# A change to a kernel

A Trainium2 kernel in raw Bass. Each change is traced through the code before it is run; then its result is given, and at the end why.

## The inputs

From the reference program:

~~~python
kernel_name = 'mk_xattn_ffn_d2_seqx_r4_2d2a1c'
~~~

The reference program's inputs, by name, type and shape:

~~~text
x: float32 [8, 256, 256]
ctx_1024: float32 [8, 256, 256]
L0_xattn_igate_w: float32 [8, 768]
L0_xattn_igate_b: float32 [8]
L0_xattn_fgate_w: float32 [8, 768]
L0_xattn_fgate_b: float32 [8]
L0_xattn_norm_w: float32 [256]
L0_ffn_Wg: float32 [256, 32]
L0_ffn_W1: float32 [32, 256, 128]
L0_ffn_W2: float32 [32, 128, 256]
L0_ffn_W3: float32 [32, 256, 128]
L0_ffn_Ws1: float32 [256, 256]
L0_ffn_Ws2: float32 [256, 256]
L0_ffn_Ws3: float32 [256, 256]
L1_xattn_pe: float32 [512, 64]
L1_xattn_W_in: float32 [256, 256]
L1_xattn_b_in: float32 [256]
L1_xattn_g_ln: float32 [256]
L1_xattn_beta_ln: float32 [256]
L1_xattn_Wp1: float32 [64, 320]
L1_xattn_bp1: float32 [320]
L1_xattn_Wp2: float32 [320, 256]
L1_xattn_bp2: float32 [256]
L1_xattn_a: float32 [1]
L1_xattn_g1: float32 [256]
L1_xattn_be1: float32 [256]
L1_xattn_W1a: float32 [256, 512]
L1_xattn_b1a: float32 [512]
L1_xattn_W1b: float32 [512, 256]
L1_xattn_b1b: float32 [256]
L1_xattn_g2: float32 [256]
L1_xattn_be2: float32 [256]
L1_xattn_W2a: float32 [256, 512]
L1_xattn_b2a: float32 [512]
L1_xattn_W2b: float32 [512, 256]
L1_xattn_b2b: float32 [256]
L1_ffn_w_router: float32 [256, 8]
L1_ffn_w_gating: float32 [256, 8]
L1_ffn_w_gate: float32 [8, 256, 1024]
L1_ffn_w_up: float32 [8, 256, 1024]
L1_ffn_w_down: float32 [8, 1024, 256]
~~~

## The kernel

This version passes the check below. Parts that the changes do not touch are left out, as marked.

~~~python
import concourse.bass as bass
from concourse import mybir
from contextlib import ExitStack
F32 = mybir.dt.float32
F32R = mybir.dt.float32r
BF16 = mybir.dt.bfloat16
U32 = mybir.dt.uint32
I32 = mybir.dt.int32
ALU = mybir.AluOpType
ACT = mybir.ActivationFunctionType
AXX = mybir.AxisListType.X
P = 128
B, SEQ, D = 8, 256, 256
NT = B * SEQ // P
# ... lines 15 to 19 left out
BLK = 512
UW = 3 * BLK
EPS = 1e-5
ARENA = 212800 // 64 * 64
U_FA, U_FB, U_L1 = 1, 3, 5
N_L1 = 32
TILES = B * SEQ * TOPK // P + E0
PAIRS = TILES // 2
EW = 3 * D
RING = 6
SLOT = (3, 4, 5, 0, 1, 2)
FAR = float(1 << 20)
U8 = 8
PLAIN = 32
M_FA = 4
# ... lines 35 to 41 stand in the diff
        base = (nc.sbuf_base + 63) // 64 * 64
        ctx.enter_context(nc.sbuf_tensor("arena", [P, ARENA], mybir.dt.uint8))
        top = [base]
        start, end = {}, {}
        def at(name, shape, dt=F32, off=None):
            n = 2 if dt == BF16 else 4
            for s in shape[1:]:
                n *= s
            n = (n + 63) // 64 * 64
            if off is None:
                off = top[0]
                top[0] += n
            start[name], end[name] = off, off + n
            return nc.alloc_sbuf_tensor_at(name, shape, dt, offset=off)
        x = at("x", [P, NT, D])
        dcw = at("dcw", [P, NT, D])
        ya = at("ya", [P, NT, D])
        xn = at("xn", [P, NT, D])
        xTH = at("xTH", [P, 2, NT * P], F32R)
        xTL = at("xTL", [P, 2, NT * P], F32R)
        wS = at("wS", [P, 2, UW])
        wH = at("wH", [P, 2, UW], F32R)
        wL = at("wL", [P, 2, UW], F32R)
        sg = at("sg", [P, 2, 512])
        hF = at("hF", [P, 2, 512])
        hH = at("hH", [P, 2, 512], F32R)
        hL = at("hL", [P, 2, 512], F32R)
        tF = at("tF", [P, 2, 512])
        ident = at("ident", [P, P])
        bcv = at("bcv", [P, 7, D])
        cols = at("cols", [P, 19])
        sc0 = at("sc0", [P, NT, E0])
        sc1 = at("sc1", [P, NT, E0])
        sc2 = at("sc2", [P, NT, E0])
# ... lines 76 to 79 left out
        mv = at("mv", [P, NT, 2])
# ... lines 81 to 95 left out
        wk = at("wk", [P, NT, TOPK])
        idS = at("idS", [P, NT, TOPK], U32)
        idG = at("idG", [P, NT, TOPK], U32)
# ... lines 99 to 102 left out
        tri = at("tri", [P, 2, P], BF16)
# ... lines 104 to 124 left out
        eS = at("eS", [P, 3, EW])
# ... lines 126 to 144 left out
        hC = at("hC", [P, B, 512], F32, start["xn"])
        xnA = at("xnA", [P, 4, D], F32, start["xn"])
        xnB = at("xnB", [P, 4, D], F32, end["xnA"])
        xnL = at("xnL", [P, 4, D], F32, end["xnB"])
        rawA = at("rawA", [P, 2, 2, BLK], F32, start["xTL"])
        fH = at("fH", [P, 2, 2, BLK], F32R, start["eS"])
        fL0 = at("fL0", [P, 2, BLK], F32R, end["xnL"])
        fL1 = at("fL1", [P, 2, BLK], F32R, start["sg"])
        bT = at("bT", [P, 2, D], F32R, start["bcv"])
# ... lines 154 to 168 stand in the diff
        xl = at("xl", [P, 4, 2, D], F32, start["ya"])
        yo = at("yo", [P, 4, 2, D], F32, end["xl"])
        rhH = at("rhH", [P, 2, 2, P], F32R, start["sg"])
        rhL = at("rhL", [P, 2, 2, P], F32R, end["rhH"])
        rs_ = at("rs_", [P, 2, 2, P], F32, start["hF"])
        rh = at("rh", [P, 2, 2, P], F32, end["rs_"])
        cmpt = at("cmpt", [1, TILES, E0], F32, start["dcw"])
        upf = at("upf", [1, PAIRS + 4], F32, end["cmpt"])
        downf = at("downf", [1, PAIRS + 4], F32, end["upf"])
        downw = at("downw", [1, PAIRS + 4], I32, end["downf"])
        lgT = at("lgT", [E0, NT * P], F32, start["vext"])
        yg = at("yg", [P, 4, TOPK, D], F32, start["vext"])
        assert end["yg"] <= end["vext"]
        zn = at("zn", [P, B, 2, D], F32, start["ya"])
# ... lines 183 to 205 left out
        ps = ctx.enter_context(nc.psum_tensor("ps", [P, 8, 512], F32))
        def sem(name):
            return ctx.enter_context(nc.semaphore(name))
# ... lines 209 to 212 left out
        first_loaded = sem("first_loaded")
        inverse_loaded = sem("inverse_loaded")
        filter_moved = sem("filter_moved")
        stage_loaded = [sem("stage0_loaded"), sem("stage1_loaded")]
# ... lines 217 to 267 left out
        xT_copied = sem("xT_copied")
        xT_high = sem("xT_high")
        xT_low = sem("xT_low")
# ... lines 271 to 274 left out
        shifted_done = sem("shifted_done")
        exp_done = sem("exp_done")
        chosen_done = sem("chosen_done")
# ... lines 278 to 287 stand in the diff
        counts_read = sem("counts_read")
        slots_done = sem("slots_done")
        table_done = sem("table_done")
# ... lines 291 to 303 left out
        tM_done = sem("tM_done")
        tHT_done = sem("tHT_done")
        tH_high = sem("tH_high")
# ... lines 307 to 313 stand in the diff
        up_done = sem("up_done")
        silu_done = sem("silu_done")
        mul_done = sem("mul_done")
# ... lines 317 to 320 left out
        evac_done = sem("evac_done")
        block = ctx.enter_context(nc.Block())
        def wait(eng, s, value):
            if not (isinstance(value, int) and value <= 0):
                eng.wait_ge(s, value)
# ... lines 326 to 328 left out
            elif value > 0:
                eng.wait_ge(shared_low, value)
        def pairs_done(k):
# ... lines 332 to 337 stand in the diff
        @block.sync
        def _(sp):
            xv = dram["x"].rearrange("b (h p) d -> p (b h) d", p=P)
            cv = dram["ctx"].rearrange("b (h p) d -> p (b h) d", p=P)
            sp.dma_start(ident[:, :], dram["ident"]).then_inc(const_loaded, 16)
            sp.dma_start(x[:, :, :], xv).then_inc(x_loaded, 16)
            sp.dma_start(cx[:, :, :], cv).then_inc(ctx_loaded, 16)
            for t, n in ((gwt, "gw"), (gbias, "gbias"), (maskT, "maskT"), (bcv, "bcv"), (cols, "cols"), (iot, "iot"), (tilen, "tilen"),
                         (tri, "tri"), (wg0, "wg0"), (wg1, "wg1"), (alog, "alog"), (nl, "nl")):
                sp.dma_start(t[tuple(slice(None) for _ in t.shape)], dram[n]).then_inc(const_loaded, 16)
            def load(u, slot, src, plain=False):
                wait(sp, w_low, u - 1)
                sp.dma_start(blocks(wS, slot, plain), src.rearrange("p (a c) -> p a c", c=BLK)).then_inc(stage_loaded[slot], 16)
            sp.wait_ge(zero_done, 1)
            zv = xs_d.rearrange("(a p c) d -> a p (c d)", p=P, c=UW // D)
            for a in range(TILES * D // UW):
                sp.dma_start(zv[a], qM[:, 6:12, :].rearrange("p i c -> p (i c)")).then_inc(zeros_stored, 16)
            sp.wait_ge(gates_done, 1)
            sp.wait_ge(vext_done, 1)
            for t, n in ((FZ, "fz"), (FW, "fw"), (Win, "win"), (peT, "pet"), (Wp1, "wp1"), (Wp2, "wp2")):
                sp.dma_start(t[tuple(slice(None) for _ in t.shape)], dram[n]).then_inc(conv_loaded, 16)
            sp.wait_ge(pv_done, B * NH)
            sp.dma_start(GI[:, :, :], dram["gi"]).then_inc(inverse_loaded, 16)
            sp.wait_ge(zlin_done, B)
            sp.dma_start(sS[:, :], dram["w0"][0]).then_inc(stage_loaded[0], 16)
            sp.wait_ge(zeros_stored, 16 * (TILES * D // UW))
            sp.wait_ge(filter_moved, 1)
            sp.wait_ge(up_done, 8)
            for i in range(2):
                sp.dma_start(rawA[:, i, :, :], dram["wab"][i].rearrange("p (a c) -> p a c", c=BLK)).then_inc(first_loaded, 16)
            for e in range(E0):
                wait(sp, ew_ready, e - 2)
                sp.dma_start(eS[:, e % 3, :], dram["wr"][e]).then_inc(estage_loaded[e % 3], 16)
# ... lines 371 to 376 stand in the diff
            ov = out_d.rearrange("b (h p) d -> p (b h) d", p=P)
            for g in range(4):
                sp.wait_ge(evac_done, 4 * (M_L1 + 4 * N_L1) - 16 + 4 * (g + 1))
                sp.dma_start(ov[:, 4 * g:4 * g + 4, :], x[:, 4 * g:4 * g + 4, :]).then_inc(out_stored, 16)
            sp.wait_ge(out_stored, 64)
        @block.vector
        def _(dve):
            steps = [0]
            def link(ins):
                steps[0] += 1
                ins.then_inc(dve_step, 1)
                dve.wait_ge(dve_step, steps[0])
            lns = [0]
            def layernorm(src, dst, counted=False, between=None):
# ... lines 391 to 397 left out
                dve.tensor_scalar(ve[:, :], mv[:, :, 1], EPS, None, ALU.add).then_inc(var_done, 1)
# ... lines 399 to 412 left out
            def statistics(src, g):
                for n in range(4 * g, 4 * g + 4):
                    last = dve.bn_stats(st[:, n, :], src[:, n, :])
                link(last)
# ... lines 417 to 540 left out
            def evacuate(m, n, g, pair, dst, scale):
                dve.wait_ge(down_done, n + 1)
                wait(dve, evac_done, m * 4)
                for t in range(4):
                    tile = 4 * g + t
                    acc = ps[:, 4 + 2 * pair + t // 2, (t % 2) * 256:(t % 2) * 256 + 256]
# ... lines 547 to 678 left out
            def hidden_low(q, b):
                dve.wait_ge(tH_high, q + 1)
                wait(dve, tile_done, pairs_done(q - 1))
                dve.tensor_tensor(rhL[:, b, :, :], ps[:, 4 + b, 0:D].rearrange("p (t c) -> p t c", t=2), f32(rhH[:, b, :, :]),
                                  ALU.subtract).then_inc(tH_low, 1)
# ... lines 684 to 707 left out
            body(PAIRS // 4 - 1, last=True)
            tile_out(PAIRS - 1, 1, 3, (PAIRS // 4 - 1) * 16)
# ... lines 710 to 756 stand in the diff
                dve.wait_ge(silu_done, n + 1)
# ... lines 758 to 827 stand in the diff
            smb = sm[:, :, :].unsqueeze(3).to_broadcast([P, NT, 2, E1])
            dve.wait_ge(logits_done, 2)
            link(dve.tensor_reduce(sm[:, :, :], l1, AXX, ALU.max))
            link(dve.tensor_tensor(s1, l1, smb, ALU.subtract))
# ... lines 832 to 834 left out
            link(dve.reciprocal(sm[:, :, :], sm[:, :, :]))
# ... lines 836 to 839 left out
            link(dve.reciprocal(sm2[:, :], sm2[:, :]))
# ... lines 841 to 844 left out
            def expert_step(it, local):
                n, b = it * 16 + (8 * U_L1 + local), local % 2
                wait_low(dve, n - 1)
                dve.wait_ge(silu_done, n + 1)
                dve.tensor_tensor(hF[:, b, :], sg[:, b, :], ps[:, 2 + b, :], ALU.mult).then_inc(mul_done, 1)
                dve.wait_ge(mul_done, n + 1 - PLAIN)
                wait(dve, down_done, n - 1)
                dve.tensor_copy(hH[:, b, :], hF[:, b, :]).then_inc(h_high, 1)
            def expert_low(it, local):
                n, b = it * 16 + (8 * U_L1 + local), local % 2
                dve.wait_ge(h_high, n + 1 - PLAIN)
                dve.tensor_tensor(hL[:, b, :], hF[:, b, :], f32(hH[:, b, :]), ALU.subtract).then_inc(h_low, 1)
            def mixed(it, pair, half):
# ... lines 858 to 860 left out
                for t in (2 * half, 2 * half + 1):
                    tile = pair % 4 * 4 + t
                    acc = ps[:, 4 + 2 * (pair % 2) + t // 2, (t % 2) * D:(t % 2) * D + D]
# ... lines 864 to 879 left out
        def _(act):
# ... lines 881 to 942 left out
            def transposed(r, gain=None, offset=None, groups=range(4)):
                for j in range(2 * groups[0], 2 * groups[-1] + 2):
# ... lines 945 to 950 left out
                    else:
                        last = act.activation(tF[:, c, :], ps[:, j % 4, :], ACT.Identity,
                                              scale=cols[:, gain + c:gain + c + 1], bias=cols[:, offset + c:offset + c + 1])
# ... lines 954 to 958 left out
            def split_high(u, slot, loaded, plain=False):
                act.wait_ge(stage_loaded[slot], loaded)
                wait(act, down_done, (u - 1) * 8)
                act.activation(blocks(wH, slot, plain), blocks(wS, slot, plain), ACT.Copy).then_inc(w_high, 1)
# ... lines 963 to 1015 left out
            def hidden_high(q, b):
                act.wait_ge(tHT_done, q + 1)
                wait(act, tile_done, pairs_done(q - 1))
                act.activation(rhH[:, b, :, :], ps[:, 4 + b, 0:D].rearrange("p (t c) -> p t c", t=2), ACT.Copy).then_inc(tH_high, 1)
            act.wait_ge(scattered, 64 * 16)
            act.wait_ge(evac_done, 4 * M_FA)
# ... lines 1022 to 1042 left out
                body(it)
            body(PAIRS // 4 - 1, last=True)
            store_pair(PAIRS - 2, 2)
# ... lines 1046 to 1123 stand in the diff
            act.wait_ge(shifted_done, 2)
            s1 = sc0[:, :, 0:16]
            act.activation(s1, s1, ACT.Exp).then_inc(exp_done, 1)
            def experts(it, last):
                for local in range(16):
                    silu(it * 16 + (8 * U_L1 + local), local % 2, PLAIN)
                    if local == 2:
                        split_high(it * 2 + (U_L1 + 1), 0, it * 16 + 16 * (U_L1 // 2 + 1))
                    if local == 10 and not last:
                        split_high(it * 2 + (U_L1 + 2), 1, it * 16 + 16 * (U_L1 // 2 + 1))
# ... lines 1134 to 1137 left out
        def _(pool):
            steps = [0]
            def link(ins):
                steps[0] += 1
                ins.then_inc(pool_step, 1)
                pool.wait_ge(pool_step, steps[0])
# ... lines 1144 to 1192 left out
            def split_low(u, slot, plain=False):
                pool.wait_ge(w_high, u + 1)
                pool.tensor_tensor(blocks(wL, slot, plain), blocks(wS, slot, plain), f32(blocks(wH, slot, plain)),
                                   ALU.subtract).then_inc(w_low, 1)
            def low(n, b):
                pool.wait_ge(h_high, n + 1)
                pool.tensor_tensor(hL[:, b, :], hF[:, b, :], f32(hH[:, b, :]), ALU.subtract).then_inc(h_low, 1)
            def split_expert(e):
                high, low_ = eHL[:, SLOT[e % RING], 0, :], eHL[:, SLOT[e % RING], 1, :]
                if e >= RING:
                    pool.wait_ge(tile_done, pool.value_load(ptab[0:1, e - RING:e - RING + 1], min_val=1, max_val=TILES + 1))
                pool.wait_ge(estage_loaded[e % 3], e // 3 * 16 + 16)
                pool.tensor_tensor(high, eS[:, e % 3, :], zcol[:, :].to_broadcast([P, EW]), ALU.add).then_inc(ew_high, 1)
                pool.wait_ge(ew_high, e + 1)
                pool.tensor_tensor(low_, eS[:, e % 3, :], f32(high), ALU.subtract).then_inc(ew_ready, 1)
            low_parts(0)
            pool.wait_ge(w_high, 1)
            pool.tensor_tensor(sL[:, :], sS[:, :], f32(sH[:, :]), ALU.subtract).then_inc(w_low, 1)
            pool.wait_ge(zeros_stored, 16 * (TILES * D // UW))
            def scatter(count):
                for _ in range(count):
# ... lines 1214 to 1216 left out
                    pool.indirect_dma_start(xs_d, bass.IndirectOffsetOnAxis(ap=idS[:, n, k:k + 1], axis=0), xn[:, n, :], None,
                                            bounds_check=TILES * P - 1, oob_is_err=False).then_inc(scattered, 16)
# ... lines 1219 to 1222 left out
            pool.wait_ge(evac_done, 4 * M_FA)
            for e in range(E0):
                if e == 3:
# ... lines 1226 to 1262 stand in the diff
                if not last:
                    split_low(it * 2 + (U_L1 + 2), 1)
            with pool.Fori(0, N_L1 // 2 - 1) as it:
                experts(it, False)
            experts(N_L1 // 2 - 1, True)
        @block.tensor
        def _(pe):
            pe.wait_ge(const_loaded, 13 * 16)
            pe.wait_ge(ctx_loaded, 16)
            for j in range(16):
                src, g, c = (cx, xn)[j // 8], j % 8 // 2, j % 2
                wait(pe, mixT_copied, j - 3)
                if src is xn:
# ... lines 1276 to 1380 left out
            def up(n, local, u, slot, muls):
# ... lines 1382 to 1387 left out
                for half in range(2 if muls is not None else 1):
                    q = 0
                    for k in range(2):
                        col = half * BLK + k * D + c * P
# ... lines 1392 to 1396 left out
            def down(n, local, m, slot, pair, opens, closes):
# ... lines 1398 to 1401 left out
                for t in range(4):
                    o = ps[:, 4 + 2 * pair + t // 2, (t % 2) * D:(t % 2 + 1) * D]
                    col = 2 * BLK + c * D
# ... lines 1405 to 1516 left out
            tile_down(PAIRS - 1, 1, wrap)
            def turn(kind, g):
                i = TURNS.index((kind, g))
# ... lines 1520 to 1528 stand in the diff
            def ffn_up(kind, g, c):
                n = FIRST + 4 * BLOCKS.index((kind, g)) + c
                if c == 0:
                    pe.wait_ge(xT_low, 8 + 2 * TURNS.index((kind, g)) + 2)
                    pe.wait_ge(w_low, 3 if kind == "A" else 5)
                pe.wait_ge(silu_done, n - 1)
                q = 0
                for k in range(2):
                    col = k * D + c % 2 * P
                    if kind == "A":
                        high, low = wH[:, 1 - c // 2, col:col + P], wL[:, 1 - c // 2, col:col + P]
                    else:
                        high, low = fH[:, c // 2, 0, col:col + P], (fL0, fL1)[c // 2][:, 0, col:col + P]
                    for w, v in ((high, xTH), (low, xTH), (high, xTL)):
                        last = pe.matmul(ps[:, n % 2, :], w, v[:, k, g * 512:(g + 1) * 512], start=q == 0, stop=q == 5)
                        q += 1
                last.then_inc(up_done, 1)
            def ffn_down(kind, g, c):
                pos = BLOCKS.index((kind, g))
                n = FIRST + 4 * pos + c
                wait_low(pe, n + 1)
                if c == 0:
                    pe.wait_ge(evac_done, 4 * (M_FA + pos - 1))
                    pe.wait_ge(bias_ready, 1)
                col = c % 2 * D
                if kind == "A":
                    high, low = (w[:, 1 - c // 2, 2 * BLK + col:2 * BLK + col + D] for w in (wH, wL))
                else:
                    high, low = fH[:, c // 2, 1, col:col + D], (fL0, fL1)[c // 2][:, 1, col:col + D]
                for t in range(4):
                    o = ps[:, 4 + 2 * (pos % 2) + t // 2, (t % 2) * D:(t % 2 + 1) * D]
                    if c == 0:
                        pe.matmul(o, oT[:, :], bT[:, "AB".index(kind), :], start=t % 2 == 0, stop=False, skip_group_check=True)
                    for q, (h, w) in enumerate(((hH, high), (hL, high), (hH, low))):
                        last = pe.matmul(o, h[:, n % 2, t * P:(t + 1) * P], w, start=False, stop=(c == 3 and q == 2),
                                         skip_group_check=True)
                last.then_inc(down_done, 1)
# ... lines 1566 to 1606 stand in the diff
            logits(3, 1, wg1H, wg1L, 16)
            def expert_up(it, local):
                up(it * 16 + (8 * U_L1 + local), local, it * 2 + (U_L1 + local // 8), 1 - local // 8, PLAIN)
            def expert_down(it, local):
                down(it * 16 + (8 * U_L1 + local), local, it * 8 + (M_L1 + local // 2), 1 - local // 8, local // 2 % 2,
# ... lines 1612 to 1625 left out
def constants(np):
# ... lines 1627 to 1642 left out
    tri = np.stack([(t < s) * 1.0, np.ones((P, P))], 1)
    nl = -np.stack([2 * p, 2 * (p + P), 2 * p + 1, 2 * (p + P) + 1], 1)
    f = np.float32
    return {"ident": np.eye(P).astype(f), "fz": forward(p).astype(f), "fw": fw.astype(f), "gi": gfull.astype(f),
            "maskT": mask, "tri": tri, "nl": nl.astype(f), "iot": np.tile(np.arange(E0), (P, 1)).astype(f),
# ... lines 1648 to 1654 left out
    I = {k: np.asarray(v) for k, v in inputs.items()}
# ... lines 1656 to 1659 left out
    A = constants(np)
# ... lines 1661 to 1692 left out
    A = {k: np.ascontiguousarray(v) for k, v in A.items()}
# ... lines 1694 to 1698 left out
~~~

## The check

Each version is built for the chip and then run in the instruction-level simulator with its race detector on. The run must end, and the outputs must be finite and agree with the reference within bounds. A version can fail by a data race, a semaphore race, a deadlock, NaN or inf, wrong values, a read of memory that it has not written, or a refusal by the build. The simulator fills memory that was never written with NaN and refuses most reads of bytes that still belong to an earlier tile.

## Change 1, to the kernel above

~~~diff
--- before.py
+++ after.py
@@ -35,7 +35,8 @@
 M_L1 = M_FA + 8
 FIRST = 8
 BLOCKS = (("A", 0), ("A", 1), ("B", 0), ("A", 2), ("B", 1), ("A", 3), ("B", 2), ("B", 3))
-TURNS = (("A", 0), ("A", 1), ("B", 0), ("A", 2), ("B", 1), ("L", 0), ("A", 3), ("B", 2), ("L", 1), ("B", 3), ("L", 2), ("L", 3))
+TURNS = (("A", 0), ("A", 1), ("B", 0), ("A", 2), ("B", 1), ("A", 3), ("L", 0), ("B", 2), ("B", 3), ("L", 1), ("L", 2), ("L", 3))
+YG = 6
 def build(nc, dram, out_d):
     ctx = ExitStack()
     with ctx:
@@ -154,15 +155,12 @@
         oT = at("oT", [P, P], F32R, start["tri"])
         bf = at("bf", [P, 2, D], F32R, start["sc1"])
         bh = at("bh", [P, 2, D], F32, start["sc3"])
-        v8 = at("v8", [P, 8], F32, start["sc2"])
-        h8 = at("h8", [P, 8], F32, end["v8"])
-        y8 = at("y8", [P, 8], F32, end["h8"])
-        u8 = at("u8", [P, 8], F32, end["y8"])
-        scA = at("scA", [P, NT], F32, end["u8"])
-        ofA = at("ofA", [P, NT], F32, end["scA"])
-        scN = at("scN", [P, 3, NT], F32, end["ofA"])
-        ofN = at("ofN", [P, 3, NT], F32, end["scN"])
-        assert end["fH"] <= end["eS"] and end["fL0"] <= end["xn"] and end["ofN"] <= end["sc2"] and end["oT"] <= end["tri"]
+        vA = at("vA", [P, 2, NT], F32, start["sc2"])
+        scl = at("scl", [P, 4, NT], F32, end["vA"])
+        ofs = at("ofs", [P, 4, NT], F32, end["scl"])
+        cb = at("cb", [P, 8], F32, end["ofs"])
+        half = at("half", [P, 2, 4], F32, end["cb"])
+        assert end["fH"] <= end["eS"] and end["fL0"] <= end["xn"] and end["half"] <= end["sc2"] and end["oT"] <= end["tri"]
         eHL = at("eHL", [P, RING, 2, EW], F32R, start["wS"])
         assert end["eHL"] <= end["wL"]
         eFlat = eHL[:, :, :, :].rearrange("p r a c -> p (r a c)")
@@ -278,10 +276,14 @@
         counts_done = sem("counts_done")
         cw_done = sem("cw_done")
         bias_ready = sem("bias_ready")
+        bias_moved = sem("bias_moved")
+        half_set = sem("half_set")
+        columns_ready = sem("columns_ready")
+        spread = {k: sem("spread" + k) for k in "ABL"}
+        rooted = {k: sem("rooted" + k) for k in "ABL"}
         scaled = {k: sem("scaled" + k) for k in "ABL"}
         normed = {k: sem("normed" + k) for k in "ABL"}
         block_added = sem("block_added")
-        rows_made = sem("rows_made")
         residual_added = sem("residual_added")
         xs_d = nc.dram_tensor("slots_in", (TILES * P, D), F32, kind="Internal").ap()
         ys_d = nc.dram_tensor("slots_out", (TILES * P, D), F32, kind="Internal").ap()
@@ -307,7 +309,7 @@
         tH_low = sem("tH_low")
         tY_done = sem("tY_done")
         tile_done = sem("tile_done")
-        gathered = [sem(f"gathered{i}") for i in range(4)]
+        gathered = [sem(f"gathered{i}") for i in range(YG)]
         combined = sem("combined")
         w_high = sem("w_high")
         w_low = sem("w_low")
@@ -332,6 +334,9 @@
             return 0 if isinstance(k, int) and k <= 0 else k * 2 + 1
         def f32(ap):
             return ap.bitcast(F32)
+        def slot_rows(n):
+            i = n % YG
+            return yg[:, i, :, :] if i < 4 else ya[:, 4 * i - 8:4 * i - 4, :]
         def blocks(t, slot, plain):
             v = t[:, slot, :].rearrange("p (a c) -> p a c", c=BLK)
             return v[:, 0:3:2, :] if plain else v
@@ -371,6 +376,7 @@
             sp.wait_ge(tile_done, TILES + 1)
             for i in range(2):
                 sp.dma_start(blocks(wS, 1 - i, True), dram["wab"][2 + i].rearrange("p (a c) -> p a c", c=BLK)).then_inc(stage_loaded[1 - i], 16)
+            sp.wait_ge(bias_moved, 1)
             with sp.Fori(0, N_L1 // 2) as it:
                 load(it * 2 + U_L1, 1, dram["w1"][bass.ds(it * 2, 1)].rearrange("a p c -> (a p) c"))
                 load(it * 2 + U_L1 + 1, 0, dram["w1"][bass.ds(it * 2 + 1, 1)].rearrange("a p c -> (a p) c"))
@@ -710,47 +716,39 @@
             def turn(kind, g):
                 return TURNS.index((kind, g))
             def combine(n):
-                dve.wait_ge(gathered[n % 4], 64 * (n // 4 + 1))
+                dve.wait_ge(gathered[n % YG], 64 * (n // YG + 1))
                 for k in range(TOPK):
-                    last = dve.scalar_tensor_tensor(x[:, n, :], yg[:, n % 4, k, :], wk[:, n, k:k + 1], x[:, n, :], ALU.mult, ALU.add)
+                    last = dve.scalar_tensor_tensor(x[:, n, :], slot_rows(n)[:, k, :], wk[:, n, k:k + 1], x[:, n, :], ALU.mult, ALU.add)
                     if k < TOPK - 1:
                         link(last)
                 last.then_inc(combined, 1)
-            def inverse_root(w):
-                v, h, y, u = v8[:, 0:w], h8[:, 0:w], y8[:, 0:w], u8[:, 0:w]
-                link(dve.tensor_scalar(h.bitcast(I32), v.bitcast(I32), 1, None, ALU.logical_shift_right))
-                link(dve.tensor_scalar(y.bitcast(I32), h.bitcast(I32), -1.0, 1597463007.0, ALU.mult, ALU.add))
-                for _ in range(3):
-                    link(dve.tensor_tensor(u, y, y, ALU.mult))
-                    link(dve.scalar_tensor_tensor(u, u, -0.5, v, ALU.mult, ALU.mult))
-                    link(dve.scalar_tensor_tensor(y, u, 1.5, y, ALU.add, ALU.mult))
-            def scales(kind, src, g):
+            def spreads(kind, g):
                 r = slice(4 * g, 4 * g + 4)
-                j = "ABL".index(kind)
-                statistics(src, g)
+                if kind == "A":
+                    dve.wait_ge(combined, 4 * g + 4)
+                statistics(ya if kind == "B" else x, g)
                 for n in range(4 * g, 4 * g + 4):
                     last = dve.bn_aggr(mv[:, n, :], st[:, n, :])
                 link(last)
-                link(dve.tensor_scalar(v8[:, 0:4], mv[:, r, 1], EPS, None, ALU.add))
+                last = dve.tensor_scalar(vA[:, 0, r], mv[:, r, 1], EPS, None, ALU.add)
                 if kind == "A":
-                    link(dve.reciprocal(u8[:, 0:4], v8[:, 0:4]))
-                    link(dve.tensor_tensor(u8[:, 0:4], u8[:, 0:4], mv[:, r, 1], ALU.mult))
-                    link(dve.tensor_scalar(v8[:, 4:8], u8[:, 0:4], EPS, None, ALU.add))
-                    inverse_root(8)
-                    dve.tensor_copy(scA[:, r], y8[:, 0:4])
-                    dve.tensor_tensor(scN[:, j, r], y8[:, 0:4], y8[:, 4:8], ALU.mult)
-                    link(dve.scalar_tensor_tensor(ofA[:, r], mv[:, r, 0], -1.0, y8[:, 0:4], ALU.mult, ALU.mult))
-                    dve.tensor_tensor(ofN[:, j, r], ofA[:, r], y8[:, 4:8], ALU.mult).then_inc(scaled[kind], 1)
+                    last = dve.tensor_scalar(vA[:, 1, r], mv[:, r, 1], 1.0 + EPS, EPS * EPS, ALU.mult, ALU.add)
+                last.then_inc(spread[kind], 1)
+                dve.wait_ge(spread[kind], g + 1)
+            def scales(kind, g):
+                r = slice(4 * g, 4 * g + 4)
+                dve.wait_ge(rooted[kind], g + 1)
+                if kind == "A":
+                    dve.scalar_tensor_tensor(ofs[:, 0:2, r], mv[:, r, 0].unsqueeze(1).to_broadcast([P, 2, 4]), -1.0, scl[:, 0:2, r],
+                                             ALU.mult, ALU.mult).then_inc(scaled[kind], 1)
                 else:
-                    inverse_root(4)
-                    dve.tensor_copy(scN[:, j, r], y8[:, 0:4])
-                    dve.scalar_tensor_tensor(ofN[:, j, r], mv[:, r, 0], -1.0, y8[:, 0:4], ALU.mult, ALU.mult).then_inc(scaled[kind], 1)
+                    j = 1 + "ABL".index(kind)
+                    dve.scalar_tensor_tensor(ofs[:, j, r], mv[:, r, 0], -1.0, scl[:, j, r], ALU.mult, ALU.mult).then_inc(scaled[kind], 1)
                 dve.wait_ge(scaled[kind], g + 1)
             def turned_low(kind, g):
                 for c in range(2):
                     dve.wait_ge(xT_copied, 8 + 2 * turn(kind, g) + c + 1)
-                    src = ps[:, 2 + c, :] if kind == "L" else tF[:, c, :]
-                    dve.tensor_tensor(xTL[:, c, g * 512:(g + 1) * 512], src, f32(xTH[:, c, g * 512:(g + 1) * 512]),
+                    dve.tensor_tensor(xTL[:, c, g * 512:(g + 1) * 512], ps[:, 2 + c, :], f32(xTH[:, c, g * 512:(g + 1) * 512]),
                                       ALU.subtract).then_inc(xT_low, 1)
             def ffn_low(kind, g, c):
                 n = FIRST + 4 * BLOCKS.index((kind, g)) + c
@@ -758,70 +756,136 @@
                 dve.tensor_tensor(hL[:, n % 2, :], hF[:, n % 2, :], f32(hH[:, n % 2, :]), ALU.subtract).then_inc(h_low, 1)
             def block_out(kind, g):
                 pos = BLOCKS.index((kind, g))
-                dst = ya if kind == "A" else x
                 dve.wait_ge(down_done, FIRST + 4 * pos + 4)
-                if kind == "A":
-                    dve.wait_ge(rows_made, 4 * g + 4)
-                else:
+                if kind == "B":
                     dve.wait_ge(residual_added, g + 1)
                 for t in range(4):
+                    n = 4 * g + t
                     acc = ps[:, 4 + 2 * (pos % 2) + t // 2, (t % 2) * D:(t % 2 + 1) * D]
-                    dve.tensor_tensor(dst[:, 4 * g + t, :], acc, dst[:, 4 * g + t, :], ALU.add).then_inc(evac_done, 1)
+                    if kind == "A":
+                        dve.scalar_tensor_tensor(ya[:, n, :], x[:, n, :], scl[:, 0, n:n + 1], acc, ALU.mult, ALU.add).then_inc(evac_done, 1)
+                    else:
+                        dve.tensor_tensor(x[:, n, :], acc, x[:, n, :], ALU.add).then_inc(evac_done, 1)
                 dve.wait_ge(evac_done, 4 * (M_FA + pos + 1))
-                if kind == "A":
-                    t = ya[:, 4 * g:4 * g + 4, :]
-                    dve.tensor_tensor(t, t, dcw[:, 4 * g:4 * g + 4, :], ALU.mult).then_inc(block_added, 1)
-                    dve.wait_ge(block_added, g + 1)
-                    scales("B", ya, g)
-                else:
-                    scales("L", x, g)
+            def gated(g):
+                for n in range(4 * g, 4 * g + 4):
+                    dve.scalar_tensor_tensor(ya[:, n, :], ya[:, n, :], ofs[:, 0, n:n + 1], dcw[:, n, :], ALU.add, ALU.mult).then_inc(block_added, 1)
+                dve.wait_ge(block_added, 4 * g + 4)
+            def weight_low(kind, i):
+                raw, high, low, gain = {"A": (rawA[:, i, :, :], blocks(wH, 1 - i, True), blocks(wL, 1 - i, True), 0),
+                                        "B": (blocks(wS, 1 - i, True), fH[:, i, :, :], (fL0, fL1)[i], 4)}[kind]
+                dve.wait_ge(w_high, 1 + 2 * "AB".index(kind) + i + 1)
+                for k in range(2):
+                    c = slice(k * D, (k + 1) * D)
+                    dve.scalar_tensor_tensor(low[:, 0, c], raw[:, 0, c], cols[:, gain + k:gain + k + 1], f32(high[:, 0, c]), ALU.mult, ALU.subtract)
+                dve.tensor_tensor(low[:, 1, :], raw[:, 1, :], f32(high[:, 1, :]), ALU.subtract).then_inc(w_low, 1)
             link(dve.tensor_copy(bf[:, :, :], bcv[:, 0:2, :]))
             link(dve.tensor_tensor(bh[:, :, :], bcv[:, 0:2, :], f32(bf[:, :, :]), ALU.subtract))
             link(dve.tensor_scalar(bh[:, :, :], bh[:, :, :], ident[:, 1:2], None, ALU.mult))
             link(dve.scalar_tensor_tensor(bT[:, :, :], f32(bf[:, :, :]), ident[:, 0:1], bh[:, :, :], ALU.mult, ALU.add))
             dve.tensor_tensor(oT[:, :], ident[:, 0:1].to_broadcast([P, P]), ident[:, 1:2].to_broadcast([P, P]), ALU.add).then_inc(bias_ready, 1)
             dve.wait_ge(bias_ready, 1)
-            for n in range(4):
-                combine(n)
-            dve.wait_ge(combined, 4)
-            scales("A", x, 0)
-            dve.wait_ge(w_low, 3)
+            weight_low("A", 0)
+            weight_low("A", 1)
+            combine(0)
+            combine(1)
+            weight_low("B", 0)
+            weight_low("B", 1)
+            dve.wait_ge(bias_moved, 1)
+            dve.tensor_tensor(cb[:, :], ps[:, 1, 0:8], cols[:, 8:16], ALU.add).then_inc(columns_ready, 1)
+            combine(2)
+            combine(3)
+            spreads("A", 0)
+            scales("A", 0)
+            combine(4)
             turned_low("A", 0)
-            for g in range(4):
-                later = [4 * g + 4 + t for t in range(4)] if g < 3 else []
-                for n in later[0:2]:
-                    combine(n)
-                ffn_low("A", g, 0)
-                ffn_low("A", g, 1)
-                if g >= 1:
-                    turned_low("B", g - 1)
-                for n in later[2:3]:
-                    combine(n)
-                ffn_low("A", g, 2)
-                if g >= 2:
-                    turned_low("L", g - 2)
-                ffn_low("A", g, 3)
-                for n in later[3:4]:
-                    combine(n)
-                if g >= 1:
-                    ffn_low("B", g - 1, 0)
-                block_out("A", g)
-                if g >= 1:
-                    ffn_low("B", g - 1, 1)
-                    ffn_low("B", g - 1, 2)
-                if later:
-                    dve.wait_ge(combined, 4 * g + 8)
-                    scales("A", x, g + 1)
-                if g >= 1:
-                    ffn_low("B", g - 1, 3)
-                    block_out("B", g - 1)
-                if later:
-                    turned_low("A", g + 1)
+            combine(5)
+            ffn_low("A", 0, 0)
+            combine(6)
+            ffn_low("A", 0, 1)
+            combine(7)
+            ffn_low("A", 0, 2)
+            spreads("A", 1)
+            ffn_low("A", 0, 3)
+            scales("A", 1)
+            block_out("A", 0)
+            turned_low("A", 1)
+            gated(0)
+            spreads("B", 0)
+            ffn_low("A", 1, 0)
+            scales("B", 0)
+            ffn_low("A", 1, 1)
+            combine(8)
+            ffn_low("A", 1, 2)
+            ffn_low("A", 1, 3)
+            turned_low("B", 0)
+            combine(9)
+            block_out("A", 1)
+            ffn_low("B", 0, 0)
+            combine(10)
+            ffn_low("B", 0, 1)
+            combine(11)
+            spreads("A", 2)
+            ffn_low("B", 0, 2)
+            scales("A", 2)
+            ffn_low("B", 0, 3)
+            gated(1)
+            spreads("B", 1)
+            turned_low("A", 2)
+            scales("B", 1)
+            ffn_low("A", 2, 0)
+            combine(12)
+            ffn_low("A", 2, 1)
+            combine(13)
+            block_out("B", 0)
+            ffn_low("A", 2, 2)
+            ffn_low("A", 2, 3)
+            turned_low("B", 1)
+            combine(14)
+            block_out("A", 2)
+            ffn_low("B", 1, 0)
+            combine(15)
+            spreads("A", 3)
+            ffn_low("B", 1, 1)
+            scales("A", 3)
+            gated(2)
+            ffn_low("B", 1, 2)
+            spreads("B", 2)
+            ffn_low("B", 1, 3)
+            scales("B", 2)
+            turned_low("A", 3)
+            spreads("L", 0)
+            block_out("B", 1)
+            ffn_low("A", 3, 0)
+            scales("L", 0)
+            ffn_low("A", 3, 1)
+            spreads("L", 1)
+            turned_low("L", 0)
+            ffn_low("A", 3, 2)
+            ffn_low("A", 3, 3)
+            turned_low("B", 2)
+            block_out("A", 3)
+            ffn_low("B", 2, 0)
+            gated(3)
+            spreads("B", 3)
+            ffn_low("B", 2, 1)
+            scales("B", 3)
+            ffn_low("B", 2, 2)
+            scales("L", 1)
+            ffn_low("B", 2, 3)
             turned_low("B", 3)
+            block_out("B", 2)
+            ffn_low("B", 3, 0)
+            spreads("L", 2)
+            ffn_low("B", 3, 1)
+            turned_low("L", 1)
+            scales("L", 2)
+            ffn_low("B", 3, 2)
+            ffn_low("B", 3, 3)
             turned_low("L", 2)
-            for c in range(4):
-                ffn_low("B", 3, c)
             block_out("B", 3)
+            spreads("L", 3)
+            scales("L", 3)
             turned_low("L", 3)
             l1 = ps[:, 4, 0:NT * 16].rearrange("p (n a e) -> p n a e", n=NT, a=2)
             s1 = sc0[:, :, 0:16].rearrange("p n (a e) -> p n a e", a=2)
@@ -1046,78 +1110,95 @@
             store_pair(PAIRS - 1, 3)
             def normalise(kind, g):
                 src, dst = {"A": (x, xnA), "B": (ya, xnB), "L": (x, xnL)}[kind]
-                j = "ABL".index(kind)
+                j = 1 + "ABL".index(kind)
                 act.wait_ge(scaled[kind], g + 1)
                 if g:
                     act.wait_ge(xT_done, 8 + 2 * TURNS.index((kind, g - 1)) + 2)
                 for t in range(4):
                     n = 4 * g + t
-                    act.activation(dst[:, t, :], src[:, n, :], ACT.Identity, scale=scN[:, j, n:n + 1],
-                                   bias=ofN[:, j, n:n + 1]).then_inc(normed[kind], 1)
-            def residual_rows(g):
-                for n in range(4 * g, 4 * g + 4):
-                    act.activation(ya[:, n, :], x[:, n, :], ACT.Identity, scale=scA[:, n:n + 1], bias=ofA[:, n:n + 1]).then_inc(rows_made, 1)
+                    act.activation(dst[:, t, :], src[:, n, :], ACT.Identity, scale=scl[:, j, n:n + 1],
+                                   bias=ofs[:, j, n:n + 1]).then_inc(normed[kind], 1)
             def turned(kind, g):
                 i = TURNS.index((kind, g))
-                older = [q for q in range(i) if TURNS[q][0] != "L"]
                 for c in range(2):
                     act.wait_ge(xT_done, 8 + 2 * i + c + 1)
-                    high = xTH[:, c, g * 512:(g + 1) * 512]
-                    if kind == "L":
-                        act.activation(high, ps[:, 2 + c, :], ACT.Identity).then_inc(xT_copied, 1)
-                    else:
-                        gain, offset = (0, 2) if kind == "A" else (4, 6)
-                        scale, bias = cols[:, gain + c:gain + c + 1], cols[:, offset + c:offset + c + 1]
-                        act.wait_ge(xT_low, 8 + 2 * older[-1] + c + 1 if older else 8)
-                        act.activation(tF[:, c, :], ps[:, 2 + c, :], ACT.Identity, scale=scale, bias=bias)
-                        act.activation(high, ps[:, 2 + c, :], ACT.Identity, scale=scale, bias=bias).then_inc(xT_copied, 1)
+                    act.activation(xTH[:, c, g * 512:(g + 1) * 512], ps[:, 2 + c, :], ACT.Identity).then_inc(xT_copied, 1)
             def ffn_silu(kind, g, c):
                 n = FIRST + 4 * BLOCKS.index((kind, g)) + c
-                col = (8 if kind == "A" else 12) + c
+                col = (0 if kind == "A" else 4) + c
                 act.wait_ge(up_done, n + 1)
                 wait_low(act, n - 1)
-                act.activation(hF[:, n % 2, :], ps[:, n % 2, :], ACT.Silu, bias=cols[:, col:col + 1])
+                act.activation(hF[:, n % 2, :], ps[:, n % 2, :], ACT.Silu, bias=cb[:, col:col + 1])
                 act.wait_ge(down_done, n - 1)
-                act.activation(hH[:, n % 2, :], ps[:, n % 2, :], ACT.Silu, bias=cols[:, col:col + 1]).then_inc(silu_done, 1)
+                act.activation(hH[:, n % 2, :], ps[:, n % 2, :], ACT.Silu, bias=cb[:, col:col + 1]).then_inc(silu_done, 1)
+            def weight_high(kind, i):
+                raw, high, gain = {"A": (rawA[:, i, :, :], blocks(wH, 1 - i, True), 0),
+                                   "B": (blocks(wS, 1 - i, True), fH[:, i, :, :], 4)}[kind]
+                for k in range(2):
+                    c = slice(k * D, (k + 1) * D)
+                    act.activation(high[:, 0, c], raw[:, 0, c], ACT.Identity, scale=cols[:, gain + k:gain + k + 1])
+                act.activation(high[:, 1, :], raw[:, 1, :], ACT.Copy).then_inc(w_high, 1)
             act.wait_ge(first_loaded, 32)
             act.wait_ge(tile_done, TILES + 1)
             for i in range(2):
-                act.activation(blocks(wH, 1 - i, True), rawA[:, i, :, :], ACT.Copy).then_inc(w_high, 1)
+                weight_high("A", i)
+            for i in range(2):
+                act.wait_ge(stage_loaded[1 - i], 16 + 16 * i)
+                weight_high("B", i)
             normalise("A", 0)
             turned("A", 0)
-            residual_rows(0)
-            for g in range(4):
-                ffn_silu("A", g, 0)
-                ffn_silu("A", g, 1)
-                if g >= 1:
-                    turned("B", g - 1)
-                ffn_silu("A", g, 2)
-                if g >= 2:
-                    turned("L", g - 2)
-                ffn_silu("A", g, 3)
-                if g == 0:
-                    for i in range(2):
-                        act.wait_ge(stage_loaded[1 - i], 16 + 16 * i)
-                        act.activation(fH[:, i, :, :], blocks(wS, 1 - i, True), ACT.Copy).then_inc(w_high, 1)
-                if g >= 1:
-                    ffn_silu("B", g - 1, 0)
-                    ffn_silu("B", g - 1, 1)
-                normalise("B", g)
-                if g >= 1:
-                    ffn_silu("B", g - 1, 2)
-                    ffn_silu("B", g - 1, 3)
-                if g < 3:
-                    normalise("A", g + 1)
-                    turned("A", g + 1)
-                    residual_rows(g + 1)
-                if g >= 1:
-                    normalise("L", g - 1)
+            act.wait_ge(columns_ready, 1)
+            for c in range(4):
+                ffn_silu("A", 0, c)
+            normalise("A", 1)
+            turned("A", 1)
+            ffn_silu("A", 1, 0)
+            ffn_silu("A", 1, 1)
+            normalise("B", 0)
+            ffn_silu("A", 1, 2)
+            ffn_silu("A", 1, 3)
+            turned("B", 0)
+            ffn_silu("B", 0, 0)
+            ffn_silu("B", 0, 1)
+            ffn_silu("B", 0, 2)
+            ffn_silu("B", 0, 3)
+            normalise("A", 2)
+            turned("A", 2)
+            ffn_silu("A", 2, 0)
+            normalise("B", 1)
+            ffn_silu("A", 2, 1)
+            ffn_silu("A", 2, 2)
+            ffn_silu("A", 2, 3)
+            turned("B", 1)
+            ffn_silu("B", 1, 0)
+            ffn_silu("B", 1, 1)
+            normalise("A", 3)
+            ffn_silu("B", 1, 2)
+            ffn_silu("B", 1, 3)
+            turned("A", 3)
+            ffn_silu("A", 3, 0)
+            normalise("L", 0)
+            ffn_silu("A", 3, 1)
+            turned("L", 0)
+            normalise("B", 2)
+            ffn_silu("A", 3, 2)
+            ffn_silu("A", 3, 3)
+            turned("B", 2)
+            ffn_silu("B", 2, 0)
+            ffn_silu("B", 2, 1)
+            normalise("B", 3)
+            ffn_silu("B", 2, 2)
+            ffn_silu("B", 2, 3)
             turned("B", 3)
+            normalise("L", 1)
+            ffn_silu("B", 3, 0)
+            ffn_silu("B", 3, 1)
+            turned("L", 1)
+            normalise("L", 2)
+            split_high(U_L1, 1, 16 * (U_L1 // 2))
+            ffn_silu("B", 3, 2)
+            ffn_silu("B", 3, 3)
             turned("L", 2)
-            for c in range(4):
-                ffn_silu("B", 3, c)
-                if c == 1:
-                    split_high(U_L1, 1, 16 * (U_L1 // 2))
             normalise("L", 3)
             turned("L", 3)
             copy_logits(1, 16)
@@ -1226,37 +1307,53 @@
                     pool.wait_ge(prod_dve, 8)
                     pool.wait_ge(zF_done, 8)
                 split_expert(e)
-            for i in range(2):
-                pool.wait_ge(w_high, 2 + i)
-                pool.tensor_tensor(blocks(wL, 1 - i, True), rawA[:, i, :, :], f32(blocks(wH, 1 - i, True)), ALU.subtract).then_inc(w_low, 1)
             pool.wait_ge(slots_done, TOPK + 1)
             for i in range(4):
                 pool.wait_ge(tile_stored[i], PAIRS // 4 * 16)
             def gather(n):
-                wait(pool, combined, n - 3)
+                wait(pool, combined, n - YG + 1)
                 for k in range(TOPK):
-                    pool.indirect_dma_start(yg[:, n % 4, k, :], None, ys_d, bass.IndirectOffsetOnAxis(ap=idG[:, n, k:k + 1], axis=0),
-                                            bounds_check=TILES * P - 1, oob_is_err=False).then_inc(gathered[n % 4], 16)
+                    pool.indirect_dma_start(slot_rows(n)[:, k, :], None, ys_d, bass.IndirectOffsetOnAxis(ap=idG[:, n, k:k + 1], axis=0),
+                                            bounds_check=TILES * P - 1, oob_is_err=False).then_inc(gathered[n % YG], 16)
             def add_residual(g):
-                pool.wait_ge(block_added, g + 1)
+                pool.wait_ge(block_added, 4 * g + 4)
                 t = x[:, 4 * g:4 * g + 4, :]
                 pool.tensor_tensor(t, t, ya[:, 4 * g:4 * g + 4, :], ALU.add).then_inc(residual_added, 1)
-            def second_low(i):
-                pool.wait_ge(w_high, 4 + i)
-                pool.tensor_tensor((fL0, fL1)[i][:, :, :], blocks(wS, 1 - i, True), f32(fH[:, i, :, :]), ALU.subtract).then_inc(w_low, 1)
-            for n in range(4):
+            def root(kind, g):
+                r = slice(4 * g, 4 * g + 4)
+                pool.wait_ge(spread[kind], g + 1)
+                if kind == "A":
+                    pool.tensor_tensor(scl[:, 0:2, r], vA[:, 0:2, r], half[:, :, :], ALU.pow).then_inc(rooted[kind], 1)
+                else:
+                    pool.tensor_tensor(scl[:, 1 + "ABL".index(kind), r], vA[:, 0, r], half[:, 0, :], ALU.pow).then_inc(rooted[kind], 1)
+            pool.memset(half[:, :, :], -0.5).then_inc(half_set, 1)
+            for n in range(6):
                 gather(n)
-            for n in range(4, 8):
+            pool.wait_ge(half_set, 1)
+            root("A", 0)
+            for n in range(6, 10):
                 gather(n)
-            for i in range(2):
-                second_low(i)
-            for g in range(4):
-                if g:
-                    add_residual(g - 1)
-                if g < 2:
-                    for n in range(4 * g + 8, 4 * g + 12):
-                        gather(n)
+            root("A", 1)
+            gather(10)
+            gather(11)
+            root("B", 0)
+            add_residual(0)
+            gather(12)
+            gather(13)
+            root("A", 2)
+            gather(14)
+            gather(15)
+            root("B", 1)
+            add_residual(1)
+            root("A", 3)
+            root("B", 2)
+            add_residual(2)
+            root("L", 0)
+            root("L", 1)
+            root("B", 3)
             add_residual(3)
+            root("L", 2)
+            root("L", 3)
             split_low(U_L1, 1)
             def experts(it, last):
                 split_low(it * 2 + (U_L1 + 1), 0)
@@ -1520,9 +1617,7 @@
                 src = {"A": xnA, "B": xnB, "L": xnL}[kind]
                 pe.wait_ge(normed[kind], 4 * g + 4)
                 for c in range(2):
-                    pe.wait_ge(xT_copied, 8 + 2 * (i - 1) + c + 1 if i else 8)
-                    if i and TURNS[i - 1][0] == "L":
-                        pe.wait_ge(xT_low, 8 + 2 * (i - 1) + c + 1)
+                    pe.wait_ge(xT_low, 8 + 2 * (i - 1) + c + 1 if i else 8)
                     for t in range(4):
                         last = pe.transpose(ps[:, 2 + c, t * P:(t + 1) * P], src[:, t, c * P:(c + 1) * P], ident[:, :])
                     last.then_inc(xT_done, 1)
@@ -1566,41 +1661,43 @@
             pe.wait_ge(tM_done, PAIRS)
             pe.wait_ge(tH_low, PAIRS)
             pe.wait_ge(tY_done, PAIRS)
+            def column_bias(kind, raw, offset):
+                for c in range(4):
+                    o = ps[:, 1, 4 * "AB".index(kind) + c:4 * "AB".index(kind) + c + 1]
+                    for k in range(2):
+                        col = k * D + c % 2 * P
+                        last = pe.matmul(o, raw[c // 2][:, 0, col:col + P], cols[:, offset + k:offset + k + 1], start=k == 0, stop=k == 1)
+                return last
+            def block(kind, g, following, between=None):
+                ffn_up(kind, g, 0)
+                ffn_up(kind, g, 1)
+                if between:
+                    turn(*between)
+                ffn_up(kind, g, 2)
+                ffn_down(kind, g, 0)
+                ffn_up(kind, g, 3)
+                ffn_down(kind, g, 1)
+                if following:
+                    turn(*following)
+                ffn_down(kind, g, 2)
+                ffn_down(kind, g, 3)
+            pe.wait_ge(first_loaded, 32)
+            column_bias("A", [rawA[:, 0, :, :], rawA[:, 1, :, :]], 2)
+            for i in range(2):
+                pe.wait_ge(stage_loaded[1 - i], 16 + 16 * i)
+            column_bias("B", [blocks(wS, 1, True), blocks(wS, 0, True)], 6).then_inc(bias_moved, 1)
             turn("A", 0)
-            for g in range(4):
-                ffn_up("A", g, 0)
-                ffn_up("A", g, 1)
-                if g >= 1:
-                    turn("B", g - 1)
-                ffn_up("A", g, 2)
-                ffn_down("A", g, 0)
-                if g >= 2:
-                    turn("L", g - 2)
-                ffn_up("A", g, 3)
-                ffn_down("A", g, 1)
-                if g >= 1:
-                    ffn_up("B", g - 1, 0)
-                ffn_down("A", g, 2)
-                if g >= 1:
-                    ffn_up("B", g - 1, 1)
-                ffn_down("A", g, 3)
-                if g >= 1:
-                    ffn_up("B", g - 1, 2)
-                    ffn_down("B", g - 1, 0)
-                    ffn_up("B", g - 1, 3)
-                    for c in range(1, 4):
-                        ffn_down("B", g - 1, c)
-                if g < 3:
-                    turn("A", g + 1)
-            turn("B", 3)
+            pe.wait_ge(columns_ready, 1)
+            block("A", 0, None)
+            turn("A", 1)
+            block("A", 1, ("B", 0))
+            block("B", 0, ("A", 2))
+            block("A", 2, ("B", 1))
+            block("B", 1, ("A", 3))
+            block("A", 3, ("B", 2), ("L", 0))
+            block("B", 2, ("B", 3))
+            block("B", 3, None, ("L", 1))
             turn("L", 2)
-            ffn_up("B", 3, 0)
-            ffn_up("B", 3, 1)
-            ffn_up("B", 3, 2)
-            ffn_down("B", 3, 0)
-            ffn_up("B", 3, 3)
-            for c in range(1, 4):
-                ffn_down("B", 3, c)
             turn("L", 3)
             pe.wait_ge(evac_done, 4 * M_L1)
             pe.wait_ge(xT_low, 32)
~~~

### Trace

1. Hunks in order.
 - `TURNS` is reordered and `YG = 6` added.
 - The `sc2` aliases become `vA, scl, ofs, cb, half`. New semaphores are `bias_moved, half_set, columns_ready, spread, rooted`; `rows_made` goes.
 - `gathered` grows to six, and `slot_rows` puts slots 4 and 5 in `ya`.
 - SP waits on `bias_moved` before loading `wS` again.
 - DVE: pow on Pool replaces `inverse_root`, `weight_low` takes over the splits, `cb` is made from bank 1, and the order is hand-written.
 - ACT: `weight_high` folds in the gain, `turned` loses `tF`, order rewritten.
 - Pool: `root` added, splits removed, gather order changed.
 - PE: `turn` waits on `xT_low`; `column_bias` writes bank 1; `block` replaces the loop.

2. Space in `sc2`. Each tile is padded to 64 bytes. Old: 4×64 + 64 + 64 + 192 + 192 = 768. New: `vA` 128, `scl` 256, `ofs` 256, `cb` 64, `half` 64 = 768. The assert against `end["sc2"]` therefore sees the same total.

3. Algebra. The old A scale was y·(v/(v+e)+e)^-½ with y=(v+e)^-½, so its square is 1/(v+e·v+e²). The new line gives `1.0 + EPS, EPS * EPS`, the same. Indices: `root` fills `scl[:,0:2]` for A, 2 for B and 3 for L; `normalise` uses `1 + "ABL".index(kind)`. They agree. The residual `x*scl0 + acc`, then `(+ofs0)*dcw`, equals the old rows plus block, gated. The gain now scales weight rows of chunk k by `cols[gain+k]`, and the offset passes through the raw weights: `cb` = Wᵀ·offset + `cols[8:16]`. Column c uses `raw[c // 2]`, matching `wH[:, 1 - c // 2]` filled from `rawA[:, i]`. B's list is slot 1, then slot 0, which matches `fH[:, i]` from `wS` slot 1-i.

4. Weight counters. `w_high`: 1 from `sH`, then A 2,3 and B 4,5. `weight_low` waits for 2,3,4,5. `w_low` reaches 3 after A and 5 after B, as `ffn_up` asks. Could Pool's first `w_low` increment race with DVE's? ACT raises `w_high` to 2 only after `tile_done` TILES+1, long after Pool's earlier split. Pool's next, `split_low(5)`, waits for `w_high` 6, which needs `down_done` 32, hence `w_low` 5 in PE's B blocks. Ordered.

5. `wS` reuse. `load(5)` into slot 1 waits for `w_low` 4, after DVE's B split of slot 1 (and ACT's read before it); `load(6)` waits for 5. PE's raw read is closed by `sp.wait_ge(bias_moved, 1)`. PE's own wait is 16 on stage 1 and 32 on stage 0 (w0 gave the first 16): right.

6. `rawA` lies on `xTL`, whose chunk 0 is 2048·4 = 8192 bytes, all of `rawA`. Does `turned_low("A", 0)` overwrite it early? On DVE it comes after both `weight_low("A")` calls and after `dve.wait_ge(bias_moved, 1)`, so PE has finished. ACT's reads came before `w_high` 3. Safe.

7. Bank 1. `column_bias` runs eight groups, each closed before the next opens; `start` clears bits, not data, as the Trainium skill's PSUM page states, so finished columns stay. The operands are fp32 from SBUF, output [128,1]. DVE reads it after `bias_moved`; PE writes bank 1 again only after `columns_ready`. Who read bank 1 before? The tile phase's bank use is left out; PE first waits for `tM_done`, `tH_low` and `tY_done` at PAIRS. The A part runs before the `stage_loaded` waits that would imply `tile_done`. The printed tile banks are 4+b only, so no conflict is shown; a residue remains.

8. Gather slots. Slot 4 is `ya` rows 8:12, slot 5 rows 12:16. `xl` takes 8192 bytes, rows 0–7, and `yo` rows 8–15, whose stores Pool awaits in `tile_stored`. Slot reuse waits for `combined` n-5, which means n-6 is consumed. Does `block_out("A", 2)` hit rows 8–11 while slot 4 is live? Its tenants are n=4 and 10; `combine(10)` precedes it on DVE. For rows 12–15, `combine(11)` precedes `block_out("A", 3)`. No overlap.

9. Turn order. PE: A0, A1, B0, A2, B1, A3, L0 (between), B2, B3, L1 (between), L2, L3. ACT's `turned` and DVE's `turned_low` list the same, equal to `TURNS`. Bank 2+c is rewritten after `xT_low` of the previous turn, and DVE's read there followed `xT_copied`, so both readers are done.

10. `xTH` columns of g: B g overwrites A g. `turned("B", 0)` stands after ACT's A1 silus; `turned("B", 3)` after B2's, later than A3's. `turned("L", 0)` stands after B0's silus, L1 after B1's, L2 after B2's and L3 after B3's. The reading matmuls have all raised `up_done`.

11. Deadlock, first trips. Pool: gathers 0–5, root A0, needing spreads after `combine(3)`. Gathers 6–9 need `combined` 1–4. Root A1 needs `combine(7)`, available. Gathers 10, 11 need 5, 6. Root B0 needs `gated(0)`; no combine lies between on DVE. Gathers 12, 13 need 7, 8; root A2 needs `combine(11)`. Closed.

12. Middle trip. In block B0 PE's turn A2 needs `normalise("A", 2)`, behind `ffn_silu("B", 0, 3)`, n=19: `up_done` 20 and `down_done` 18, both before the turn, and `h_low` 10 (18 less `U8`), given by `ffn_low("B", 0, 1)` before `scales("A", 2)`. In B1, A3 is normalised before silu 2; `scales("A", 3)` needs only lows 0 and 1. In A3, turn L0 stands after up 1; `normalise("L", 0)` follows silu 0, and `scales("L", 0)` follows low 0 and Pool's `add_residual(2)`, which needs `block_added` 12 from `gated(2)`, earlier. No cycle.

13. Last trip. `normalise("L", 2)` stands before `ffn_silu("B", 3, 2)`; `scales("L", 2)` needs low 1 and root L2, after `add_residual(3)`, fed by `gated(3)` before. `split_high(5)` needs `down_done` 32 (A3 ends at n=31) and stage 1 at 32. L3 follows `block_out("B", 3)`. Progress holds.

14. Shared statistics. `mv` and `vA` rows of g are rewritten by B only after `scales("A", g)`, and by L only after `scales("B", g)`: L1 after B1, L2 after B2, L3 after B3. Pool's reads finished under `rooted`. `half` is set by Pool and awaited through `half_set`; its `sc2` bytes are reused after `slots_done`.

15. Pool `ALU.pow` in `tensor_tensor` has SBUF operands and positive bases; the Trainium skill does not list its ALU ops. Names: `block` is local to the tensor function, with decorators outside; `half` as a loop name in `up` is local too.

16. Weighing. No printed line leads to a failure. The riskiest new access is `column_bias` in bank 1: its later uses are closed by `columns_ready`, its earlier readers only by the three PAIRS waits over unseen banks. A race there is possible, not shown; Pool's pow comes next. The forecast is a pass.

Verdict before the run: it passes the check (chance of passing: 73 in 100).

### Result

The version passed the check. It also gave the right result on a Trainium2 chip.

## Why change 1 passed

A near version failed with a data race:

~~~text
RaceCondition: Single-core race (core 0)
WRITE(wS_55) without proper synchronization with prior op READ(wS_55) which is PE instruction #2166, but this WRITE is only synchronized with PE instructions through #2155. The current op is SDMA packets on HWDGE queue of SP (qSPDynamicHW) engines 0,1,2,3,4,5,6,7,8,9,10,11,12,13,14,15 (#75 on engine 0).
Prior Instruction I-12760 :  PE Matmult out=[dt.float32@ps_set+517:[[4096, 128], [1, 1]]] in=[dt.float32@cols_65_set+6:[[19, 128], [1, 1]], dt.float32@wS_55_set+1664:[[3072, 128], [1, 128]]] start_tensor_calc=True stop_tensor_calc=False tile_size=(128, 128) tile_position=(0, 0) 
[cut]
~~~

From that version to this one:

~~~diff
--- before.py
+++ after.py
@@ -377,4 +377,5 @@
             for i in range(2):
                 sp.dma_start(blocks(wS, 1 - i, True), dram["wab"][2 + i].rearrange("p (a c) -> p a c", c=BLK)).then_inc(stage_loaded[1 - i], 16)
+            sp.wait_ge(bias_moved, 1)
             with sp.Fori(0, N_L1 // 2) as it:
                 load(it * 2 + U_L1, 1, dram["w1"][bass.ds(it * 2, 1)].rearrange("a p c -> (a p) c"))
~~~

The tightest spot is the reuse of `wS`. `column_bias` adds a new reader: PE reads the raw B weights in `blocks(wS, 1, True)` and `blocks(wS, 0, True)`. The SP loads that refill those slots wait in `load` only on `w_low`: 4 for `u` = 5 into slot 1, 5 for `u` = 6 into slot 0. Those counts come from DVE's `weight_low("B", i)`, which follows ACT's high part through `w_high`. They order ACT and DVE before the load, but say nothing of PE, and DVE's own wait on `bias_moved` stands after both increments.

`sp.wait_ge(bias_moved, 1)` closes it. The semaphore sits on the last B matmul, and TensorE matmuls complete in program order, as the Trainium skill's TensorE page states, so all sixteen bias matmuls have then read their weights.

Without that line the race appeared. The message's read is `wS_55` at 1664 = 1536 + 128, with `cols` at 6 and `ps` at 517 = 512 + 5: slot 1, kind B, `c` = 1, `k` = 0. The write is SDMA traffic of SP's queue, likely `load` 5 into slot 1; the message does not name the DMA line. The only differing line is that wait. The rule, from the message: a write needs a synchronized path from each earlier reader on another engine.

The trace in hindsight. Step 5 decided it: it gave the two `w_low` counts, 4 and 5, saw that they cover DVE and ACT, and closed PE's raw read with `sp.wait_ge(bias_moved, 1)`. The near version's race is on exactly that read. Step 16 ranked bank 1 as the riskiest place, and its earlier readers rested on left-out tile-phase lines; the result shows no race there under the simulator. Step 15 left Pool's `ALU.pow` open; the build accepted it and the chip run gave the right result. Step 14's reuse of the `sc2` bytes also rested partly on unprinted lines.

To carry over. When an engine becomes a new reader of a staging buffer, check that the refill waits on that engine's completion; a count raised by the older readers does not cover it unless they waited for that engine before raising the count.
